# A change to a kernel

A Trainium2 kernel in raw Bass. Each change is traced through the code before it is run; then its result is given, and at the end why.

## The inputs

From the reference program:

~~~python
kernel_name = 'mk_gnn_ffn_d1_gnn_r8_0ea2b2'
~~~

The reference program's inputs, by name, type and shape:

~~~text
x: float32 [1250, 512]
src: int32 [20000]
dst: int32 [20000]
edge_attr_128: float32 [20000, 128]
L0_gnn_W1: float32 [512, 640]
L0_gnn_b1: float32 [512]
L0_gnn_W2: float32 [512, 512]
L0_gnn_b2: float32 [512]
L0_gnn_W_ih: float32 [1536, 512]
L0_gnn_W_hh: float32 [1536, 512]
L0_gnn_b_ih: float32 [1536]
L0_gnn_b_hh: float32 [1536]
L0_gnn_gamma: float32 [512]
L0_gnn_beta: float32 [512]
L0_gnn_run_mean: float32 [512]
L0_gnn_run_var: float32 [512]
L0_ffn_router_w1: float32 [128, 512]
L0_ffn_router_b1: float32 [128]
L0_ffn_router_w2: float32 [8, 128]
L0_ffn_router_b2: float32 [8]
L0_ffn_norm_s_w: float32 [512]
L0_ffn_norm_s_b: float32 [512]
L0_ffn_norm_t_w: float32 [512]
L0_ffn_norm_t_b: float32 [512]
L0_ffn_sp_in_w: float32 [4, 1536, 512]
L0_ffn_sp_in_b: float32 [4, 1536]
L0_ffn_sp_out_w: float32 [4, 512, 512]
L0_ffn_sp_out_b: float32 [4, 512]
L0_ffn_tq_w: float32 [4, 512, 512]
L0_ffn_tq_b: float32 [4, 512]
L0_ffn_tk_w: float32 [4, 512, 512]
L0_ffn_tk_b: float32 [4, 512]
L0_ffn_tv_w: float32 [4, 512, 512]
L0_ffn_tv_b: float32 [4, 512]
L0_ffn_tp_w: float32 [4, 512, 512]
L0_ffn_tp_b: float32 [4, 512]
L0_ffn_cross_in_w: float32 [1536, 512]
L0_ffn_cross_in_b: float32 [1536]
L0_ffn_cross_out_w: float32 [512, 512]
L0_ffn_cross_out_b: float32 [512]
L0_ffn_norm_mlp_w: float32 [512]
L0_ffn_norm_mlp_b: float32 [512]
L0_ffn_mlp_w1: float32 [2048, 512]
L0_ffn_mlp_b1: float32 [2048]
L0_ffn_mlp_w2: float32 [512, 2048]
L0_ffn_mlp_b2: float32 [512]
~~~

## The kernel

This version passes the check below. Parts that the changes do not touch are left out, as marked.

~~~python
from contextlib import ExitStack
import numpy as np
import concourse.bass as bass
from concourse import mybir
F32 = mybir.dt.float32
F16 = mybir.dt.float16
I32 = mybir.dt.int32
U32 = mybir.dt.uint32
ALU = mybir.AluOpType
ACT = mybir.ActivationFunctionType
AX = mybir.AxisListType
N = 1250
E = 20000
D = 512
ED = 128
P = 125
NT = N // P
ET = E // P
GE = 4
NG = ET // GE
GW = GE * P
KD = D // 128
H = 8
HD = D // H
FF = 4 * D
CH = [(0, 500), (500, 500), (1000, 250)]
PB = 2 * P
NC = len(CH)
SG = 64.0
SF = 16.0
EPS = 1e-5
QK_SCALE = HD ** -0.5
MASKED = -60000.0
MASK_GAIN = 2048.0
R32, R16 = 3, 5
AHEAD = 3
PAGE = 5160
EXPERTS = 4
VEC = {}
# ... lines 40 to 43 left out
NV = sum(n for _, n in VEC.values())
ROW = {"b1": 0, "b2": 1, "cv": 2, "cout": 3, "m2": 4}
def program(nc, a, out):
    ctx = ExitStack()
    with ctx:
        def sb(name, shape, dt):
            return ctx.enter_context(nc.sbuf_tensor(name, shape, dt))
        def sem(name):
            return ctx.enter_context(nc.semaphore(name))
        bank = [ctx.enter_context(nc.psum_tensor(f"bank{i}", [128, 512], F32)) for i in range(8)]
# ... lines 54 to 60 left out
        t32 = scratch[:, 0:1536].rearrange("p (c n) -> p c n", c=NC)
# ... lines 62 to 96 left out
        def vcol(name, i=0, n=1):
            at = VEC[name][0] + i
            return vec[:, bass.ds(at, n)]
        def rows(p):
            return page[p][0:P, 0:NT * D].rearrange("p (t d) -> p t d", t=NT)
        def cols(p):
            return page[p][:, 0:KD * N].rearrange("p (k n) -> p k n", k=KD)
        def split(p):
            return page[p][:, 0:KD * N].bitcast(F16).rearrange("p (s k n) -> p s k n", s=2, k=KD)
        def exps32(x, v, w):
            at = v % R32 * 500
            return page[x["p"]][0:P, at:at + w]
        def exps16(x, v, w, part):
            at = R32 * 500 + (2 * (v % R16) + part) * 250
            return page[x["p"]][0:P, at:at + 250].bitcast(F16)[:, 0:w]
        def values(x):
            return page[x["v"]][0:P, 0:NT * H * 129 // 2].bitcast(F16)
        def hidden(s, m, i, n0, w):
            return pages[:, 2 * s * PAGE:2 * s * PAGE + 8 * N].bitcast(F16)[:, bass.ds((4 * m + i) * N + n0, w)]
# ... lines 116 to 132 left out
        proj_d = nc.dram_tensor("proj_d", (N, D), F32, kind="Internal").ap()
        x1_d = nc.dram_tensor("x1_d", (P, NT * D), F32, kind="Internal").ap()
        xl_d = nc.dram_tensor("xl_d", (P, NT * D), F32, kind="Internal").ap()
        xt_d = nc.dram_tensor("xt_d", (128, KD * N), F32, kind="Internal").ap()
        win_d = nc.dram_tensor("win_d", (NG, 4), I32, kind="Internal").ap()
        in_ld = sem("in_ld")
        x_ld = sem("x_ld")
        pool_c = sem("pool_c")
        dve_c = sem("dve_c")
        link_s = sem("link_s")
# ... lines 143 to 146 left out
        f_mm = sem("f_mm")
        f_act = sem("f_act")
        f_lo = sem("f_lo")
# ... lines 150 to 210 left out
        F_TILES, T_TILES, LOWS = {}, {}, {}
        g = l = t = 0
        for name, kind, tiles, low in [
                ("hT", "F", KD * NC, 1), ("P", "T", NT, 0), ("aggT", "F", KD * NC, 1), ("M", "F", KD * NC, 1),
                ("r", "F", KD * NC, 0), ("z", "F", KD * NC, 0), ("n", "F", KD * NC, 0), ("x1", "T", NT, 0),
                ("xn", "F", KD * NC, 1), ("xt", "F", KD * NC, 1),
                ("sq", "F", KD * NC, 1), ("sk", "F", KD * NC, 1), ("sv", "T", NT, 0),
                ("so", "F", KD * NC, 1), ("cq", "F", KD * NC, 1),
# ... lines 219 to 231 left out
        def since(v, units, ring):
            return ring if v >= ring else v + units - max(w for w in range(units) if w % ring == v)
        def f_read(name):
            return F_TILES[name][1] + NC
        def f_split(name):
            return LOWS[name][1] + NC
        def t_read(name):
            return T_TILES[name][1] + 2
        UNITS = [("w1a", "w1T", None, 0, 0, KD, SG, "P"), ("w1b", "w1T", None, D, 0, 1, SG, "aggT"),
# ... lines 241 to 253 left out
        UNIT = {u[0]: i for i, u in enumerate(UNITS)}
        SLOT = {u[0]: i % 4 for i, u in enumerate(UNITS)}
        BEFORE = {u[0]: UNITS[i - 4][7] if i >= 4 else None for i, u in enumerate(UNITS)}
        SLOT.update(down0=4, down1=5, down2=SLOT["up0"], down3=SLOT["up1"])
        BEFORE.update(down0="co", down1="co", down2="up0", down3="up1")
        extra = page[7][:, 0:2 * KD * D].bitcast(F16).rearrange("p (u s k n) -> p u s k n", u=2, s=2, k=KD)
        def slot(name):
            i = SLOT[name]
            return slots[:, i] if i < 4 else extra[:, i - 4]
        CHUNKS = [(i, k) for i, u in enumerate(UNITS) for k in range(u[5])]
        SPLIT_AT = {}
        for n, (i, k) in enumerate(CHUNKS):
            SPLIT_AT[UNITS[i][0]] = n + 1
        FIRST_AFTER_EDGES = CHUNKS.index((UNIT["hhr"], 0))
        ATT = [dict(n="s", q=7, k=3, ring=2, v=6, o=4, p=1, causal=False),
# ... lines 269 to 285 left out
        def maximum_units(causal):
            if causal:
                return [[(t, k0, min(w, (t + 1) * P - k0), 0, (t + 1) * P - k0 <= w)]
                        for t in range(NT) for k0, w in CH if k0 < (t + 1) * P]
            return ([[(t, k0, w, 0, False)] for t in range(NT) for k0, w in CH[0:2]]
                    + [[(t + r, CH[2][0], PB, r * PB, False) for r in range(2)] for t in range(0, NT, 2)])
# ... lines 292 to 303 left out
        ATT_END = [dict(u=x["u0"] + len(x["units"]) * H, a=x["a0"] + len(x["maxima"]) * H, b=x["b0"] + NC * H)
                   for x in ATT]
        E_BANKS = (0, 1, 6, 7)
        S_BANKS, M_BANKS, O_BANKS = (0, 1, 7), (2, 5), (3, 4)
        def due(x, u, after, head, before):
            nu = len(x["units"])
            for e, c in sorted(x["ends"].items()):
                if e + after == u:
                    yield head, c
                elif e + after - nu == u and before:
                    yield before, c
        def head_loop(engine, body):
            body((0, 0, 0), None, (1, 0, 1))
            with engine.Fori(0, H // 2 - 1) as i:
                body((2 * i + 1, i, 1), (2 * i, i, 0), (2 * i + 2, i + 1, 0))
                body((2 * i + 2, i + 1, 0), (2 * i + 1, i, 1), (2 * i + 3, i + 1, 1))
            body((H - 1, H // 2 - 1, 1), (H - 2, H // 2 - 1, 0), None)
        def tail(x, steps):
            nu = len(x["units"])
            for u in range(nu, nu + 6):
                for after, step in steps:
                    for hd, c in due(x, u, after, (H - 1, H // 2 - 1, 1), None):
                        step(hd, c)
        def operands(x, par):
            return [page[x["ring"]][:, 0:KD * N].bitcast(F16)[:, (4 * par + j) * N:(4 * par + j + 1) * N]
                    for j in range(4)]
        block = ctx.enter_context(nc.Block())
        @block.sync
        def _(sp):
            for s, v in ((f_act, NC), (f_lo, NC), (t_ev, 2), (ea_lo, 2), (e_mm, GE), (e_sum, 2 * GE), (e_hi, 2),
                         (e_lo, 2), (a_mx, 2), (s_mm, NT), (s_add, NT), (v_lo, 1), (p_st[0], 16), (p_st[1], 16),
                         (s_exp, 3), (s_plo, R32), (s_pv, R16), (o_raw, 2), (o_norm, 1), (o_ev, 2)):
                sp.sem_inc(s, v)
            sp.dma_start(vec[:], a["vec"]).then_inc(in_ld, 16)
            sp.dma_start(srcs, a["src_pt"]).then_inc(in_ld, 16)
            sp.dma_start(dsts, a["dst_pt"]).then_inc(in_ld, 16)
            sp.dma_start(grp_i, a["dst_g"]).then_inc(in_ld, 16)
            sp.dma_start(rowb[:], a["rowv"][0:1, :].to_broadcast([P, D])).then_inc(row_ld, 16)
            def load_weights(first, last, pick):
                for n in range(first, last):
                    i, k = CHUNKS[n]
                    _, name, expert, r0, c0, _, _, _ = UNITS[i]
                    if n >= 4:
                        sp.wait_ge(w_split, n - 3)
                    src = a[name]
                    if expert:
                        src = src[bass.ds(pick[expert], 1), r0 + 128 * k:r0 + 128 * k + 128, c0:c0 + D]
                        src = src.rearrange("a p n -> (a p) n")
                    else:
                        src = src[r0 + 128 * k:r0 + 128 * k + 128, c0:c0 + D]
                    sp.dma_start(stage[:, n % 4, :], src).then_inc(w_ld[n % 4], 16)
            def load_operands(x, i, par):
                k_both, k_high, q_high, q_low = operands(x, par)
                def part(src, hi_lo):
                    return page[src][64 * par:64 * par + 64, 0:KD * N].bitcast(F16)[:, bass.ds(i * N + hi_lo * KD * N, N)]
                for dst, src in ((k_both[0:64, :], part(x["k"], 0)), (k_both[64:128, :], part(x["k"], 1)),
                                 (q_high[0:64, :], part(x["q"], 0)), (q_high[64:128, :], part(x["q"], 0))):
                    sp.dma_start(dst, src).then_inc(big_ld[par], 16)
                for dst, src in ((k_high[0:64, :], part(x["k"], 0)), (q_low[0:64, :], part(x["q"], 1))):
                    sp.dma_start(dst, src).then_inc(small_ld[par], 16)
            def attention_operands(a):
                x, nu = ATT[a], len(ATT[a]["units"])
                sp.wait_ge(f_lo, f_split(x["n"] + "k"))
                sp.wait_ge(f_act, f_read(x["n"] + "k"))
                if a == 0:
                    sp.wait_ge(sp_io, 48)
                load_operands(x, 0, 0)
                def head(hd, before, after):
                    if after:
                        sp.wait_ge(s_sc, x["u0"] + hd[0] * nu + 1)
                        load_operands(x, *after[1:])
                head_loop(sp, head)
# ... lines 376 to 380 left out
            for j in range(NT):
                sp.wait_ge(t_ev, T_TILES["P"][0] + j + 1 + 2)
                sp.dma_start(proj_d[j * P:(j + 1) * P, :], rowst[0:P, j % 2, :]).then_inc(p_st[j % 2], 16)
            sp.wait_ge(f_mm, F_TILES["hT"][1])
            with sp.Fori(0, NG // 2) as i:
                for s in range(2):
# ... lines 387 to 391 left out
            sp.wait_ge(agg_done, 1)
            sp.wait_ge(f_mm, F_TILES["aggT"][1])
            sp.dma_start(b2f, a["rowv"][ROW["b2"]:ROW["b2"] + 1, :].to_broadcast([NT, D])).then_inc(b2_ld, 16)
            sp.dma_start(rw1, a["rw1T"].rearrange("(k p) n -> p k n", p=128)).then_inc(rw_ld, 16)
# ... lines 396 to 426 left out
            for j in range(NT):
                sp.wait_ge(t_ev, T_TILES["down"][0] + j + 1 + 2)
                sp.dma_start(out[j * P:(j + 1) * P, :], rows(5)[:, j, :]).then_inc(o_st, 16)
            sp.wait_ge(o_st, 16 * NT)
        @block.gpsimd
        def _(pool):
            pool.memset(ident[:], 0.0).then_inc(pool_c, 1)
            pool.memset(blockdiag[:], 0.0).then_inc(pool_c, 1)
            pool.memset(tri, 1.0).then_inc(pool_c, 1)
            pool.iota(node_id[:], pattern=[[1, N]], base=0, channel_multiplier=0,
                      allow_small_or_imprecise_dtypes=True).then_inc(pool_c, 1)
            pool.wait_ge(pool_c, 4)
            pool.affine_select(out=ident[:], in_=ident[:], compare_op=ALU.not_equal, fill=1.0, base=0,
                               pattern=[[-1, 128]], channel_multiplier=1).then_inc(pool_c, 1)
            pool.affine_select(out=blockdiag[:], in_=blockdiag[:], compare_op=ALU.not_equal, fill=1.0, base=0,
                               pattern=[[-1, NT], [0, P]], channel_multiplier=1).then_inc(pool_c, 1)
            for o in range(2):
                pool.affine_select(out=tri[:, o, :], in_=tri[:, o, :], compare_op=ALU.is_ge, fill=0.0,
                                   base=-1 - o, pattern=[[1, NG]], channel_multiplier=-1).then_inc(pool_c, 1)
            def split_weights(first, last):
                for n in range(first, last):
                    i, k = CHUNKS[n]
                    scale = UNITS[i][6]
                    name = UNITS[i][0]
                    if k == 0 and BEFORE[name]:
                        was = BEFORE[name]
                        if was in F_TILES:
                            pool.wait_ge(f_mm, F_TILES[was][1])
                        elif was in T_TILES:
                            pool.wait_ge(t_mm, T_TILES[was][1])
                    pool.wait_ge(w_ld[n % 4], 16 * (n // 4 + 1))
                    pool.tensor_scalar(stage[:, n % 4, :], stage[:, n % 4, :], scale, 1.0,
                                       ALU.mult, ALU.mult).then_inc(w_sc, 1)
                    pool.wait_ge(w_sc, n + 1)
                    pool.tensor_copy(slot(name)[:, 0, k, :], stage[:, n % 4, :]).then_inc(w_hi, 1)
                    pool.wait_ge(w_hi, n + 1)
                    pool.tensor_tensor(slot(name)[:, 1, k, :], stage[:, n % 4, :], slot(name)[:, 0, k, :],
                                       ALU.subtract).then_inc(w_split, 1)
            split_weights(0, FIRST_AFTER_EDGES)
            for s in range(2):
                pool.wait_ge(p_st[s], 16 * NT // 2 + 16)
            pool.wait_ge(in_ld, 64)
            with pool.Fori(0, NG // 2) as i:
                for s in range(2):
                    pool.wait_ge(e_sum, (2 * i + s) * GE + GE)
                    pool.tensor_copy(idx_ring[:, s, :], srcs[:, bass.ds((2 * i + s) * GE, GE)]).then_inc(g_ix, 1)
                    pool.wait_ge(ea_hi, 2 * i + s + 1)
                    pool.wait_ge(g_ix, 2 * i + s + 1)
                    pool.tensor_tensor(eal[:, s, :], eas[:, s, :], eah[:, s, :], ALU.subtract).then_inc(ea_lo, 1)
                    for q in range(GE):
                        pool.indirect_dma_start(
                            gath[:, s * GE + q, :], None, proj_d,
                            bass.IndirectOffsetOnAxis(ap=idx_ring[:, s, q:q + 1], axis=0)).then_inc(g_ld[s * GE + q], 16)
            pool.wait_ge(e_lo, ET + 2)
            pool.memset(mask_s, 0.0).then_inc(pool_c, 1)
            pool.memset(mask_t, 0.0).then_inc(pool_c, 1)
            pool.wait_ge(pool_c, 10)
            pool.affine_select(out=mask_s, in_=mask_s, compare_op=ALU.is_ge, fill=MASKED, base=0,
                               pattern=[[1, P]], channel_multiplier=-1).then_inc(pool_c, 1)
            pool.affine_select(out=mask_t, in_=mask_t, compare_op=ALU.is_ge, fill=MASKED, base=0,
                               pattern=[[-1, P]], channel_multiplier=1).then_inc(pool_c, 1)
            split_weights(FIRST_AFTER_EDGES, len(CHUNKS))
        @block.tensor
        def _(pe):
            def f_gemm(name, units, start_waits):
# ... lines 492 to 494 left out
                    pe.wait_ge(w_split, SPLIT_AT[u[0]])
                g0 = F_TILES[name][0]
                with pe.Fori(0, KD) as i:
                    for c, (n0, w) in enumerate(CH):
                        pe.wait_ge(f_act, g0 + i * NC + c + 1)
                        todo = [(u, xp, s, r, k) for u, xp in units for k in range(KD)
                                for s, r in ((0, 0), (0, 1), (1, 0))]
                        for m, (u, xp, s, r, k) in enumerate(todo):
                            mm = pe.matmul(bank[c][:, 0:w], slot(u)[:, s, k, bass.ds(i * 128, 128)],
                                           split(xp)[:, r, k, n0:n0 + w], start=(m == 0), stop=(m == len(todo) - 1))
                        mm.then_inc(f_mm, 1)
            def f_transpose(name, src, start_waits):
                for s, v in start_waits:
                    pe.wait_ge(s, v)
                g0 = F_TILES[name][0]
                for k in range(KD):
                    for c, (n0, w) in enumerate(CH):
                        pe.wait_ge(f_act, g0 + k * NC + c + 1)
                        for q in range(w // P):
                            mm = pe.transpose(bank[c][:, q * P:(q + 1) * P],
                                              rows(src)[:, n0 // P + q, k * 128:(k + 1) * 128], ident[0:P, 0:P])
                        mm.then_inc(f_mm, 1)
            def t_gemm(name, pairs, start_waits):
                for s, v in start_waits:
                    pe.wait_ge(s, v)
                t0 = T_TILES[name][0]
                with pe.Fori(0, NT // 2) as i:
                    for b in range(2):
                        pe.wait_ge(t_ev, t0 + 2 * i + b + 1)
                        todo = [(x, u, k, s, r) for x, u in pairs for k in range(KD)
                                for s, r in ((0, 0), (0, 1), (1, 0))]
                        for m, (x, u, k, s, r) in enumerate(todo):
                            mm = pe.matmul(bank[3 + b][0:P, :], x(s, k, bass.ds((2 * i + b) * P, P)),
                                           slot(u)[:, r, k, :], start=(m == 0), stop=(m == len(todo) - 1))
                        mm.then_inc(t_mm, 1)
            def of(p):
                return lambda s, k, n: split(p)[:, s, k, n]
# ... lines 532 to 538 left out
            pe.wait_ge(w_split, SPLIT_AT["w1b"])
            pe.wait_ge(f_act, f_read("hT"))
            pe.wait_ge(dve_c, 1)
            pe.wait_ge(win_io, 32)
            def group(n0, s):
                pe.wait_ge(ea_lo, n0 + 1 + 2)
                for q in range(GE):
                    pe.wait_ge(e_sum, n0 * GE + q - GE + 1 + 2 * GE)
                    for m, (x, wt) in enumerate(((eah, 0), (eah, 1), (eal, 0))):
                        mm = pe.matmul(bank[E_BANKS[q]][0:P, :], x[:, s, q * P:(q + 1) * P],
                                       slot("w1b")[:, wt, 0, :], start=(m == 0), stop=(m == 2))
                    mm.then_inc(e_mm, 1)
# ... lines 551 to 575 left out
            f_transpose("aggT", 5, [])
            pe.wait_ge(f_lo, f_split("aggT"))
            pe.wait_ge(c_s, 1)
            pe.wait_ge(w_split, SPLIT_AT["w2"])
            g0 = F_TILES["M"][0]
            with pe.Fori(0, KD) as i:
                for c, (n0, w) in enumerate(CH):
                    pe.wait_ge(f_act, g0 + i * NC + c + 1)
                    for m, (s, r) in enumerate(((0, 0), (0, 1), (1, 0))):
                        pe.matmul(bank[c][:, 0:w], b2h[:, s, bass.ds(i * 128, 128)], cnth[:, r, n0:n0 + w],
                                  start=(m == 0), stop=False)
                    for k in range(KD):
                        for s, r in ((0, 0), (0, 1), (1, 0)):
                            mm = pe.matmul(bank[c][:, 0:w], slot("w2")[:, s, k, bass.ds(i * 128, 128)],
                                           split(4)[:, r, k, n0:n0 + w], start=False, stop=(k == KD - 1 and s == 1))
                    mm.then_inc(f_mm, 1)
            for gate in "rz":
                pe.wait_ge(w_split, SPLIT_AT["hh" + gate])
# ... lines 594 to 596 left out
            with pe.Fori(0, KD) as i:
                for c, (n0, w) in enumerate(CH):
                    pe.wait_ge(f_act, g0 + i * NC + c + 1)
                    for b, u, xp in ((0, "ihn", 5), (5, "hhn", 3)):
                        for k in range(KD):
                            for s, r in ((0, 0), (0, 1), (1, 0)):
                                mm = pe.matmul(bank[b + c][:, 0:w], slot(u)[:, s, k, bass.ds(i * 128, 128)],
                                               split(xp)[:, r, k, n0:n0 + w], start=(k == 0 and s == 0 and r == 0),
                                               stop=(k == KD - 1 and s == 1))
                    mm.then_inc(f_mm, 1)
            pe.wait_ge(n_new, KD)
            t0 = T_TILES["x1"][0]
# ... lines 609 to 629 left out
            def queries_keys(at, x):
                n = at["n"]
                pe.wait_ge(w_split, SPLIT_AT[n + "k" if n == "c" else n + "q"])
                pe.wait_ge(f_lo, f_split({"s": "xn", "t": "cq", "c": "to"}[n]))
                if n != "c":
                    f_gemm(n + "q", [(n + "q", x)], [])
                f_gemm(n + "k", [(n + "k", x)], [])
            def attention(a, x, source):
# ... lines 638 to 688 left out
                def big_loaded(i, par):
                    pe.wait_ge(big_ld[par], 64 * (4 * a + 1) + 64 * i)
                def small_loaded(i, par):
                    pe.wait_ge(small_ld[par], 32 * (4 * a + 1) + 32 * i)
                    pe.wait_ge(m_sh, 2 * (x["h0"] + 2 * i + par) + 2)
                def turn(h, par):
                    pe.wait_ge(m_all, x["h0"] + h + 1)
                    pe.transpose(bank[6][0:NT, 0:P], mx[:, par, :], ident[0:P, 0:P]).then_inc(m_t, 1)
                def turn_sums(hd, c):
                    n = x["b0"] + NC * hd[0] + c
                    pe.wait_ge(o_raw, n + 1 + 2)
                    pe.wait_ge(o_norm, n - 1 + 1 + 1)
                    for j in range(CH[c][1] // P):
                        mm = pe.matmul(bank[6][0:P, 504 + j:505 + j],
                                       oraw[HD:HD + 1, (hd[2] * NC + c) % 2, j * P:(j + 1) * P],
                                       ident[HD:HD + 1, HD:HD + 1], start=(j == 0), stop=(j == CH[c][1] // P - 1),
                                       skip_group_check=True)
                    mm.then_inc(o_den, 1)
                def spread(hd, c):
                    pe.wait_ge(o_rec, x["b0"] + NC * hd[0] + c + 1)
                    for j in range(CH[c][1] // P):
                        mm = pe.matmul(bank[6][HD:128, j * P:(j + 1) * P], rinv[:, j:j + 1].to_broadcast([P, HD]),
                                       ident[0:P, 0:P], start=(j == 0), stop=(j == CH[c][1] // P - 1),
                                       skip_group_check=True)
                    mm.then_inc(o_bc, 1)
# ... lines 714 to 736 left out
                for j in range(NT):
                    pe.wait_ge(t_ev, t0 + j + 1)
                    for k in range(KD):
                        for m, (p, r) in enumerate(((0, 0), (0, 1), (1, 0))):
# ... lines 741 to 744 left out
                    for e in x["first"][j]:
                        if e == 0:
                            pe.wait_ge(f_act, f_read(x["n"] + "k"))
                            big_loaded(0, 0)
                        maxima(0, 0, e)
# ... lines 750 to 758 left out
            def attention_over(k):
                return [(o_ev, ATT_END[k]["b"] + 2), (s_exp, ATT_END[k]["u"] + 3), (a_mx, ATT_END[k]["a"] + 2)]
# ... lines 761 to 777 left out
        def _(act):
            def f_tile(name, i, c, w, t_dst, hi_dst, func, scale, bias):
                g, lw = F_TILES[name][0] + i * NC + c, LOWS[name][0] + i * NC + c
                act.wait_ge(f_mm, g + 1)
                act.wait_ge(f_lo, lw + 1)
                act.activation(t_dst, bank[c][:, 0:w], func, bias=bias, scale=scale)
                act.activation(hi_dst, bank[c][:, 0:w], func, bias=bias, scale=scale).then_inc(f_act, 1)
            def f_evac(name, dst, scale, bias, func=ACT.Identity):
                with act.Fori(0, KD) as i:
                    for c, (n0, w) in enumerate(CH):
                        f_tile(name, i, c, w, t32[:, c, 0:w], dst(0, i, n0, w), func, scale, bias(i))
            def page_of(p):
                return lambda s, i, n0, w: page[p][:, 0:KD * N].bitcast(F16)[:, bass.ds(i * N + s * KD * N + n0, w)]
            def layer_norm_sd(k):
                act.wait_ge(ln_var, k)
                act.activation(rstd[:], rstd[:], ACT.Sqrt).then_inc(ln_sd, 1)
            def vecs(name):
                return lambda i: vcol(name, i)
            for j in range(NT):
                act.dma_start(rows(1)[:, j, :], a["x"][j * P:(j + 1) * P, :]).then_inc(x_ld, 16)
            act.wait_ge(ln_var, 1)
            act.activation(bns[:, 0, :], bns[:, 0, :], ACT.Sqrt)
            layer_norm_sd(1)
            for k in range(KD):
                for c, (n0, w) in enumerate(CH):
                    f_tile("hT", k, c, w, cols(2)[:, k, n0:n0 + w], split(3)[:, 0, k, n0:n0 + w], ACT.Identity, 1.0, 0.0)
            def attributes(n0, s, loads):
                act.wait_ge(ea_ld[s], 16 * loads)
                act.wait_ge(e_mm, n0 * GE)
                act.activation(eah[:, s, :], eas[:, s, :], ACT.Copy).then_inc(ea_hi, 1)
            def relus(n0, s):
                behind = act.value_load(win[:, bass.ds(n0 * 4 + 3, 1)], min_val=NT, max_val=NG * NT + NT)
                act.wait_ge(s_mm, behind)
                for q in range(GE):
                    n = n0 * GE + q
                    act.wait_ge(e_sum, n + 1 + 2 * GE)
                    act.activation(relu[:, s * GE + q, 0, :], esum[:, q % 2, :], ACT.Relu).then_inc(e_hi, 1)
            act.wait_ge(win_io, 32)
# ... lines 816 to 826 left out
            for gate, p, b in (("r", 6, 0), ("z", 7, KD)):
                with act.Fori(0, KD) as i:
                    for c, (n0, w) in enumerate(CH):
                        act.wait_ge(f_mm, F_TILES[gate][0] + i * NC + c + 1)
                        act.activation(page[p][:, bass.ds(i * N + n0, w)], bank[c][:, 0:w], ACT.Sigmoid,
                                       bias=bsum[:, bass.ds(i + b, 1)], scale=1.0 / SG).then_inc(f_act, 1)
            with act.Fori(0, KD) as i:
                for c, (n0, w) in enumerate(CH):
                    act.wait_ge(n_hr, i * NC + c + 1)
                    act.activation(page[4][:, bass.ds(i * N + n0, w)], t32[:, c, 0:w], ACT.Tanh,
                                   bias=vcol("b_ih", i + 2 * KD), scale=1.0 / SG).then_inc(f_act, 1)
            act.wait_ge(t_ev, t_read("x1"))
            act.dma_start(x1_d, page[1][0:P, 0:NT * D]).then_inc(sp_io, 16)
            layer_norm_sd(2)
            layer_norm_sd(3)
            act.wait_ge(ln_tile, NT)
            act.dma_start(xl_d, page[2][0:P, 0:NT * D]).then_inc(sp_io, 16)
            act.wait_ge(r_mm, 1)
            act.activation(rs[:, 0:KD], bank[7][:, 0:KD], ACT.Copy, scale=1.0 / N).then_inc(r_act, 1)
            act.wait_ge(r_mm, 2)
            act.activation(rs[:, 4:5], bank[7][:, 8:9], ACT.Gelu, bias=vcol("rb1")).then_inc(r_act, 1)
            for name, hi, w_, b_ in (("xn", 4, "ns_w", "ns_b"), ("xt", 5, "nt_w", "nt_b")):
                for k in range(KD):
                    for c, (n0, w) in enumerate(CH):
                        f_tile(name, k, c, w, t32[:, c, 0:w] if name == "xn" else cols(6)[:, k, n0:n0 + w],
                               split(hi)[:, 0, k, n0:n0 + w], ACT.Identity, vcol(w_, k), vcol(b_, k))
            act.wait_ge(f_act, f_read("xt"))
            act.dma_start(xt_d, page[6][:, 0:KD * N]).then_inc(sp_io, 16)
            def value_highs(x, a):
                t0 = T_TILES[x["n"] + "v"][0]
                with act.Fori(0, NT // 2) as i:
                    for b in range(2):
                        act.wait_ge(t_ev, t0 + 2 * i + b + 1 + 2)
                        act.activation(
                            values(x)[:, bass.ds((2 * i + b) * H * 129, H * 129)].rearrange(
                                "p (h c) -> p h c", h=H)[:, :, 0:HD],
                            rowst[0:P, b, :].rearrange("p (h c) -> p h c", h=H), ACT.Copy).then_inc(v_hi, 1)
            def exponentials(x):
                nu = len(x["units"])
                def exps(h, par, u):
                    n, v = x["u0"] + h * nu + u, par * nu + u
                    w = sum(piece[2] for piece in x["units"][u][1])
                    b = bank[S_BANKS[v % 3]]
                    act.wait_ge(s_sc, n + 1)
                    act.wait_ge(s_plo, n - since(v, 2 * nu, R32) + 1 + R32)
                    act.activation(exps32(x, v, w), b[0:P, 0:w], ACT.Exp, scale=QK_SCALE)
                    act.wait_ge(s_pv, n - since(v, 2 * nu, R16) + 1 + R16)
                    act.activation(exps16(x, v, w, 0), b[0:P, 0:w], ACT.Exp, scale=QK_SCALE).then_inc(s_exp, 1)
                def outputs(hd, c):
                    n, at = x["b0"] + NC * hd[0] + c, (hd[2] * NC + c) % 2
                    u = [e for e in x["ends"] if x["ends"][e] == c][0]
                    act.wait_ge(s_pv, x["u0"] + hd[0] * nu + u + 1 + R16)
                    act.wait_ge(o_norm, n - 2 + 1 + 1)
                    act.activation(oraw[:, at, 0:CH[c][1]], bank[O_BANKS[at]][0:HD + 1, 0:CH[c][1]],
                                   ACT.Copy).then_inc(o_raw, 1)
                def output_high(hd, c):
                    n, (n0, w) = x["b0"] + NC * hd[0] + c, CH[c]
                    at = slice(64 * hd[2], 64 * hd[2] + 64)
                    act.wait_ge(o_norm, n + 1 + 1)
                    act.activation(page[x["o"]][at, 0:KD * N].bitcast(F16)[:, bass.ds(hd[1] * N + n0, w)],
                                   onorm[at, 0:w], ACT.Copy).then_inc(o_hi, 1)
                def head(hd, before, after):
                    for u in range(nu):
                        if u + 2 < nu:
                            exps(hd[0], hd[2], u + 2)
                        elif after:
                            exps(after[0], after[2], u + 2 - nu)
                        for one in due(x, u, 0, hd, before):
                            outputs(*one)
                        for one in due(x, u, 4, hd, before):
                            output_high(*one)
# ... lines 898 to 917 left out
            with act.Fori(0, KD) as i:
                for c, (n0, w) in enumerate(CH):
                    act.wait_ge(to_sum, i * NC + c + 1)
                    act.activation(page_of(4)(0, i, n0, w), t32[:, c, 0:w], ACT.Identity,
                                   bias=vtp[:, bass.ds(i + 2 * KD, 1)]).then_inc(f_act, 1)
            x = ATT[2]
            act.wait_ge(f_mm, F_TILES["to"][1])
            act.dma_start(page[5][0:P, 0:NT * D], xl_d).then_inc(back, 16)
            f_evac("ck", page_of(1), 1.0 / SF, vecs("ck_b"))
# ... lines 927 to 940 left out
        def _(dve):
# ... lines 942 to 944 left out
            def link(ins):
                chain.k += 1
                ins.then_inc(link_s, 1)
                dve.wait_ge(link_s, chain.start + chain.k)
            def row_stats(j, src):
                return dve.bn_stats(stats[:, j, :], rows(src)[:, j, :])
            def layer_norm(k, src, dst, have_stats=False, tile_out=None):
                if not have_stats:
                    for j in range(NT):
                        last = row_stats(j, src)
                    link(last)
                for j in range(NT):
                    last = dve.bn_aggr(mv[:, j, :], stats[:, j, :])
                link(last)
                dve.tensor_scalar(rstd[:], mv[:, :, 1], EPS, None, ALU.add).then_inc(ln_var, 1)
                dve.wait_ge(ln_sd, k)
                link(dve.reciprocal(rstd[:], rstd[:]))
                for j in range(NT):
                    last = dve.tensor_scalar(rows(dst)[:, j, :], rows(src)[:, j, :], mv[:, j, 0:1], rstd[:, j:j + 1],
                                             ALU.subtract, ALU.mult)
                    if tile_out:
                        last.then_inc(ln_tile, 1)
                        tile_out(j)
                if tile_out:
                    dve.wait_ge(ln_tile, NT)
                else:
                    last.then_inc(ln_out, 1)
                    dve.wait_ge(ln_out, k - 1 if k > 1 else k)
            def low(name, i, c, w, t_src, hi_src, lo_dst):
                dve.wait_ge(f_act, F_TILES[name][0] + i * NC + c + 1 + NC)
                dve.tensor_tensor(lo_dst, t_src, hi_src, ALU.subtract).then_inc(f_lo, 1)
            def page_of(p):
                return lambda s, i, n0, w: page[p][:, 0:KD * N].bitcast(F16)[:, bass.ds(i * N + s * KD * N + n0, w)]
            def f_lows(name, dst):
                with dve.Fori(0, KD) as i:
                    for c, (n0, w) in enumerate(CH):
                        low(name, i, c, w, t32[:, c, 0:w], dst(0, i, n0, w), dst(1, i, n0, w))
            dve.memset(ones16[:], 1.0)
            dve.memset(ones32[:], 1.0)
            dve.memset(rows(5), 0.0)
            dve.memset(lg[:], -3e38)
            link(dve.memset(cnt[:], 0.0))
            dve.wait_ge(pool_c, 8)
            dve.tensor_scalar(gain16[:], ident[:], MASK_GAIN, None, ALU.mult).then_inc(dve_c, 1)
            dve.wait_ge(in_ld, 64)
            dve.tensor_tensor(bsum[:, 0:8], vec[:, VEC["b_ih"][0]:VEC["b_ih"][0] + 8],
                              vec[:, VEC["b_hh"][0]:VEC["b_hh"][0] + 8], ALU.add)
            dve.tensor_scalar(bsum[:, 8:12], vec[:, VEC["b_hh"][0] + 8:VEC["b_hh"][0] + 12], SG, None, ALU.mult)
            v0 = VEC["gamma"][0]
            dve.tensor_scalar(bns[:, 0, :], vec[:, v0 + 12:v0 + 16], EPS, None, ALU.add)
            dve.wait_ge(x_ld, 16 * NT)
            layer_norm(1, 1, 6)
            for k in range(KD):
                for c, (n0, w) in enumerate(CH):
                    low("hT", k, c, w, cols(2)[:, k, n0:n0 + w], split(3)[:, 0, k, n0:n0 + w],
                        split(3)[:, 1, k, n0:n0 + w])
            dve.tensor_copy(dstf, dsts)
            link(dve.tensor_copy(grp_f, grp_i))
            dve.tensor_reduce(gw[:, 0:1], grp_f, AX.X, ALU.min)
            link(dve.tensor_reduce(gw[:, 1:2], grp_f, AX.X, ALU.max))
            edges_of_tiles = node_id[0:NG, P:N:P]
            for q in range(2):
                last = dve.tensor_scalar(gw[:, 2 + 9 * q:11 + 9 * q], edges_of_tiles, gw[:, q:q + 1], None, ALU.is_le)
            link(last)
            for q in range(2):
                last = dve.tensor_reduce(gw[:, 21 + q:22 + q], gw[:, 2 + 9 * q:11 + 9 * q], AX.X, ALU.add)
            link(last)
            link(dve.tensor_scalar(gw[:, 23:24], gw[:, 22:23], 1.0, None, ALU.add))
            dve.tensor_tensor(gw[:, 20:21], gw[:, 23:24], gw[:, 21:22], ALU.subtract).then_inc(win_s, 1)
# ... lines 1014 to 1021 left out
            with dve.Fori(0, NT // 2) as i:
                for b in range(2):
                    dve.wait_ge(t_mm, t0 + 2 * i + b + 1)
                    dve.wait_ge(p_st[b], 16 * i + 16)
                    dve.scalar_tensor_tensor(out=rowst[0:P, b, :], in0=bank[3 + b][0:P, :], scalar=1.0 / SG,
                                             in1=rowb[:], op0=ALU.mult, op1=ALU.add).then_inc(t_ev, 1)
            def tiles(n0, s, gath_done):
                def relu_low(q):
                    dve.wait_ge(e_hi, n0 * GE + q + 1 + 2)
                    dve.scalar_tensor_tensor(out=relu[:, s * GE + q, 1, :], in0=esum[:, q % 2, :], scalar=0.0,
                                             in1=relu[:, s * GE + q, 0, :], op0=ALU.max,
                                             op1=ALU.subtract).then_inc(e_lo, 1)
                for q in range(GE):
# ... lines 1035 to 1038 left out
                    dve.scalar_tensor_tensor(out=esum[:, q % 2, :], in0=bank[E_BANKS[q]][0:P, :], scalar=1.0 / SG,
                                             in1=gath[:, s * GE + q, :], op0=ALU.mult, op1=ALU.add).then_inc(e_sum, 1)
                    dve.tensor_scalar(onehot[:, s * GE + q, :], node_id[:], dstf[:, bass.ds(n, 1)], None, ALU.is_equal)
                    if q >= 1:
                        relu_low(q - 1)
                relu_low(GE - 1)
            def windows(n0):
                first, end, number = (dve.value_load(win[:, bass.ds(n0 * 4 + c, 1)], min_val=lo, max_val=hi)
                                      for c, lo, hi in ((0, 0, NT - 1), (1, 1, NT), (2, 1, NG * NT + NT)))
                with dve.Fori(first, end) as j:
                    dve.wait_ge(s_mm, number + j + 1)
                    dve.wait_ge(s_add, number + j)
                    dve.tensor_tensor(page[5][0:P, bass.ds(j * D, D)], page[5][0:P, bass.ds(j * D, D)],
                                      bank[2][0:P, :], ALU.add)
                    dve.tensor_tensor(cnt[:, bass.ds(j, 1)], cnt[:, bass.ds(j, 1)], bank[5][0:P, 0:1],
                                      ALU.add).then_inc(s_add, 1)
            dve.wait_ge(win_io, 32)
            tiles(0, 0, 16)
# ... lines 1057 to 1080 left out
            def new_front(i, c, n0, w):
                dve.wait_ge(f_mm, F_TILES["n"][0] + i * NC + c + 1)
                r = page[6][:, bass.ds(i * N + n0, w)]
                link(dve.scalar_tensor_tensor(out=t32[:, c, 0:w], in0=bank[5 + c][:, 0:w],
                                              scalar=bsum[:, bass.ds(i + 8, 1)], in1=r, op0=ALU.add, op1=ALU.mult))
                dve.tensor_tensor(t32[:, c, 0:w], t32[:, c, 0:w], bank[c][:, 0:w], ALU.add).then_inc(n_hr, 1)
            def new_back(i):
                n, h, d, z = (page[p][:, bass.ds(i * N, N)] for p in (4, 2, 6, 7))
                dve.wait_ge(f_act, F_TILES["n"][0] + (i + 1) * NC + NC)
                link(dve.tensor_tensor(d, h, n, ALU.subtract))
                link(dve.tensor_tensor(d, d, z, ALU.mult))
                link(dve.tensor_tensor(d, d, n, ALU.add))
                link(dve.tensor_scalar(d, d, bns[:, 0, bass.ds(i, 1)], bns[:, 1, bass.ds(i, 1)], ALU.mult, ALU.add))
                dve.tensor_tensor(h, h, d, ALU.add).then_inc(n_new, 1)
            base = chain.start + chain.k
            links = NC + 4
            dve.wait_ge(f_act, f_read("z"))
            for c, (n0, w) in enumerate(CH):
                new_front(0, c, n0, w)
# ... lines 1100 to 1109 left out
            for j in range(NT + 1):
                if j < NT:
                    dve.wait_ge(t_mm, t0 + j + 1)
                    dve.tensor_tensor(rows(1)[:, j, :], rows(1)[:, j, :], bank[3 + j % 2][0:P, :],
                                      ALU.add).then_inc(t_ev, 1)
                if j:
                    dve.wait_ge(t_ev, t0 + j + 2)
                    last = row_stats(j - 1, 1)
            link(last)
            def next_stats(j):
                if j:
                    dve.wait_ge(ln_tile, j)
                    row_stats(j - 1, 2)
            layer_norm(2, 1, 2, True, next_stats)
            link(row_stats(NT - 1, 2))
            layer_norm(3, 2, 3, True)
            dve.wait_ge(r_mm, 3)
            link(dve.tensor_tensor(lg[:, 0:8], bank[7][0:1, 16:24], rb2[:], ALU.add))
            dve.tensor_copy(lg[:, 8:12], lg[:, 0:4])
            link(dve.tensor_copy(lg[:, 16:20], lg[:, 4:8]))
            dve.max(lg[:, 24:32], lg[:, 8:16])
            link(dve.max(lg[:, 32:40], lg[:, 16:24]))
            dve.max_index(choice[:, 0:8], lg[:, 24:32], lg[:, 8:16]).then_inc(r_ix, 1)
            dve.max_index(choice[:, 8:16], lg[:, 32:40], lg[:, 16:24]).then_inc(r_ix, 1)
            for name, p in (("xn", 4), ("xt", 5)):
                for k in range(KD):
                    for c, (n0, w) in enumerate(CH):
                        low(name, k, c, w, t32[:, c, 0:w] if name == "xn" else cols(6)[:, k, n0:n0 + w],
                            split(p)[:, 0, k, n0:n0 + w], split(p)[:, 1, k, n0:n0 + w])
            def values_out(x, a, maxima):
                t0 = T_TILES[x["n"] + "v"][0]
                dve.wait_ge(row_ld, 16 * (a + 2))
                dve.memset(values(x).rearrange("p (s c) -> p s c", c=129)[:, :, HD:HD + 1], 1.0)
                for par in range(2):
                    last = dve.memset(operands(x, par)[1][HD:HD + NT, :], 1.0 / QK_SCALE)
                last.then_inc(eight, 1)
                for j in range(NT):
                    dve.wait_ge(t_mm, t0 + j + 1)
                    dve.wait_ge(v_lo, a * NT + j - 2 + 1 + 1 if j >= 2 else a * NT + 1)
                    dve.scalar_tensor_tensor(out=rowst[0:P, j % 2, :], in0=bank[3 + j % 2][0:P, :], scalar=1.0 / SF,
                                             in1=rowb[:], op0=ALU.mult, op1=ALU.add).then_inc(t_ev, 1)
                    for e in x["first"][j]:
                        maxima(0, 0, e)
                    v = values(x)[:, j * H * 129:(j + 1) * H * 129].rearrange("p (h c) -> p h c", h=H)
                    dve.wait_ge(v_hi, a * NT + j + 1)
                    dve.wait_ge(t_ev, t0 + j + 1 + 2)
                    dve.tensor_tensor(v[:, :, HD + 1:2 * HD + 1], rowst[0:P, j % 2, :].rearrange("p (h c) -> p h c", h=H),
                                      v[:, :, 0:HD], ALU.subtract).then_inc(v_lo, 1)
            def attention(x, a):
                units, nu, nm = x["units"], len(x["units"]), len(x["maxima"])
                def prob_low(h, par, u):
                    n, v = x["u0"] + h * nu + u, par * nu + u
                    w = sum(piece[2] for piece in units[u][1])
                    dve.wait_ge(s_exp, n + 1 + 3)
                    dve.tensor_tensor(exps16(x, v, w, 1), exps32(x, v, w), exps16(x, v, w, 0),
                                      ALU.subtract).then_inc(s_plo, 1)
                def maxima(h, par, e):
                    pieces = x["maxima"][e]
                    t, k0, w, _, _ = pieces[0]
                    b = bank[M_BANKS[(par * nm + e) % 2]]
                    dve.wait_ge(a_mm, x["a0"] + h * nm + e + 1)
                    dve.tensor_reduce(mxs[:, par, t:t + len(pieces), k0 // 500],
                                      b[0:P, 0:len(pieces) * w].rearrange("p (a n) -> p a n", a=len(pieces)), AX.X,
                                      ALU.max).then_inc(a_mx, 1)
                def all_maxima(h, par):
                    dve.wait_ge(a_mx, x["a0"] + h * nm + nm + 2)
                    dve.tensor_reduce(mx[:, par, :], mxs[:, par, :, :], AX.X, ALU.max).then_inc(m_all, 1)
                def shifts(h, par, half):
                    t = slice(half * NT // 2, (half + 1) * NT // 2)
                    dve.wait_ge(m_t, x["h0"] + h + 1)
                    dve.scalar_tensor_tensor(
                        out=operands(x, par)[3][HD:HD + NT, :].rearrange("p (a b) -> p a b", a=NT)[:, t, :],
                        in0=bank[6][0:NT, 0:P].unsqueeze(1).to_broadcast([NT, NT // 2, P]), scalar=-QK_SCALE,
                        in1=blockdiag[:, t, :], op0=ALU.mult, op1=ALU.mult).then_inc(m_sh, 1)
                def invert(hd, c):
                    n = x["b0"] + NC * hd[0] + c
                    dve.wait_ge(o_den, n + 1)
                    dve.reciprocal(rinv[:, 0:CH[c][1] // P], bank[6][0:P, 504:504 + CH[c][1] // P]).then_inc(o_rec, 1)
                def normalise(hd, c):
                    n, w = x["b0"] + NC * hd[0] + c, CH[c][1]
                    at = slice(64 * hd[2], 64 * hd[2] + 64)
                    dve.wait_ge(o_bc, n + 1)
                    dve.wait_ge(o_ev, n - 1 + 1 + 2)
                    dve.tensor_tensor(onorm[at, 0:w], bank[6][HD:128, 0:w], oraw[0:HD, (hd[2] * NC + c) % 2, 0:w],
                                      ALU.mult).then_inc(o_norm, 1)
                def output_low(hd, c):
                    n, (n0, w) = x["b0"] + NC * hd[0] + c, CH[c]
                    at = slice(64 * hd[2], 64 * hd[2] + 64)
                    hi, lo = (page[x["o"]][at, 0:KD * N].bitcast(F16)[:, bass.ds(hd[1] * N + (p * KD * N + n0), w)]
                              for p in range(2))
                    dve.wait_ge(o_hi, n + 1)
                    dve.tensor_tensor(lo, onorm[at, 0:w], hi, ALU.subtract).then_inc(o_ev, 1)
                def head(hd, before, after):
                    h, _, par = hd
# ... lines 1204 to 1293 left out
def kernel(**inputs):
# ... lines 1295 to 1299 left out
    def fm(x):
        return x.reshape(-1, 128).T
    def fm4(x):
        return x.reshape(x.shape[0], -1, 128).transpose(0, 2, 1)
# ... lines 1304 to 1328 left out
    a = {k: nc.dram_tensor("in_" + k, x.shape, mybir.dt.from_np(x.dtype), kind="ExternalInput").ap()
         for k, x in arrays.items()}
    out = nc.dram_tensor("out", (N, D), F32, kind="ExternalOutput").ap()
# ... lines 1332 to 1336 left out
~~~

## The check

Each version is built for the chip and then run in the instruction-level simulator with its race detector on. The run must end, and the outputs must be finite and agree with the reference within bounds. A version can fail by a data race, a semaphore race, a deadlock, NaN or inf, wrong values, a read of memory that it has not written, or a refusal by the build. The simulator fills memory that was never written with NaN and refuses most reads of bytes that still belong to an earlier tile.

## Change 1, to the kernel above

~~~diff
--- before.py
+++ after.py
@@ -510,6 +510,8 @@
                 for k in range(KD):
                     for c, (n0, w) in enumerate(CH):
                         pe.wait_ge(f_act, g0 + k * NC + c + 1)
+                        if name == "xt":
+                            pe.wait_ge(f_lo, LOWS[name][0] + k * NC + c + 1)
                         for q in range(w // P):
                             mm = pe.transpose(bank[c][:, q * P:(q + 1) * P],
                                               rows(src)[:, n0 // P + q, k * 128:(k + 1) * 128], ident[0:P, 0:P])
@@ -845,12 +847,16 @@
             act.activation(rs[:, 0:KD], bank[7][:, 0:KD], ACT.Copy, scale=1.0 / N).then_inc(r_act, 1)
             act.wait_ge(r_mm, 2)
             act.activation(rs[:, 4:5], bank[7][:, 8:9], ACT.Gelu, bias=vcol("rb1")).then_inc(r_act, 1)
-            for name, hi, w_, b_ in (("xn", 4, "ns_w", "ns_b"), ("xt", 5, "nt_w", "nt_b")):
-                for k in range(KD):
-                    for c, (n0, w) in enumerate(CH):
-                        f_tile(name, k, c, w, t32[:, c, 0:w] if name == "xn" else cols(6)[:, k, n0:n0 + w],
-                               split(hi)[:, 0, k, n0:n0 + w], ACT.Identity, vcol(w_, k), vcol(b_, k))
-            act.wait_ge(f_act, f_read("xt"))
+            for k in range(KD):
+                for c, (n0, w) in enumerate(CH):
+                    f_tile("xn", k, c, w, t32[:, c, 0:w], split(4)[:, 0, k, n0:n0 + w], ACT.Identity,
+                           vcol("ns_w", k), vcol("ns_b", k))
+            for k in range(KD):
+                for c, (n0, w) in enumerate(CH):
+                    act.wait_ge(f_mm, F_TILES["xt"][0] + k * NC + c + 1)
+                    act.activation(split(5)[:, 0, k, n0:n0 + w], bank[c][:, 0:w], ACT.Identity,
+                                   bias=vcol("nt_b", k), scale=vcol("nt_w", k)).then_inc(f_act, 1)
+            act.wait_ge(f_lo, f_split("xt"))
             act.dma_start(xt_d, page[6][:, 0:KD * N]).then_inc(sp_io, 16)
             def value_highs(x, a):
                 t0 = T_TILES[x["n"] + "v"][0]
@@ -1131,11 +1137,16 @@
             link(dve.max(lg[:, 32:40], lg[:, 16:24]))
             dve.max_index(choice[:, 0:8], lg[:, 24:32], lg[:, 8:16]).then_inc(r_ix, 1)
             dve.max_index(choice[:, 8:16], lg[:, 32:40], lg[:, 16:24]).then_inc(r_ix, 1)
-            for name, p in (("xn", 4), ("xt", 5)):
-                for k in range(KD):
-                    for c, (n0, w) in enumerate(CH):
-                        low(name, k, c, w, t32[:, c, 0:w] if name == "xn" else cols(6)[:, k, n0:n0 + w],
-                            split(p)[:, 0, k, n0:n0 + w], split(p)[:, 1, k, n0:n0 + w])
+            for k in range(KD):
+                for c, (n0, w) in enumerate(CH):
+                    low("xn", k, c, w, t32[:, c, 0:w], split(4)[:, 0, k, n0:n0 + w], split(4)[:, 1, k, n0:n0 + w])
+            for k in range(KD):
+                for c, (n0, w) in enumerate(CH):
+                    dve.wait_ge(f_mm, F_TILES["xt"][0] + k * NC + c + 1)
+                    link(dve.tensor_scalar(cols(6)[:, k, n0:n0 + w], bank[c][:, 0:w], vcol("nt_w", k),
+                                           vcol("nt_b", k), ALU.mult, ALU.add))
+                    low("xt", k, c, w, cols(6)[:, k, n0:n0 + w], split(5)[:, 0, k, n0:n0 + w],
+                        split(5)[:, 1, k, n0:n0 + w])
             def values_out(x, a, maxima):
                 t0 = T_TILES[x["n"] + "v"][0]
                 dve.wait_ge(row_ld, 16 * (a + 2))
~~~

### Trace

1. The diff, hunk by hunk.
 - Tensor, `f_transpose`: for `"xt"` only, an added wait on `f_lo` per tile, ahead of transposes into `bank[c]`, c = 0..2.
 - Scalar: the joint xn/xt loop is split. xn keeps `f_tile`. xt now waits on `f_mm` only, writes the high half `split(5)[:, 0]` from `bank[c]`, and increments `f_act`. The wait before the `xt_d` DMA changes from `f_act` to `f_lo`.
 - Vector: xn lows are unchanged. For xt, a wait on `f_mm`, a `tensor_scalar` from `bank[c]` to `cols(6)` under `link`, then `low`.

2. Numbers. With 12 tiles per F entry, the table gives hT 0-11, aggT 12-23, M 24-35, r 36-47, z 48-59, n 60-71, xn 72-83, xt 84-95, sq from 96. Lows count hT 0-11, aggT 12-23, M 24-35, xn 36-47, xt 48-59, sq from 60. Both `f_act` and `f_lo` start at NC = 3 through `sp.sem_inc`.

3. Added wait on the tensor engine: does it cover the vector reads of the preceding use of each bank? At k=0, c=0 it needs `f_lo` >= 49, which is 3 + 46, so xn lows through 45 are done (xn tile 9, bank 0). At k=2, c=1 it needs 48+7+1 = 56 = 3 + 53, so xt lows 48..52 are done, including xt tile 4 (bank 1). At k=3, c=2 it needs 60 = 3 + 57, so lows 48..56 are done, xt tile 8 (bank 2). Inside the xt transposes, each bank's vector read is complete before it is overwritten: `link` waits for the `tensor_scalar`, and only then does `low` increment `f_lo`. The distance holds, but it ends at xt tile 8. Tiles 9, 10 and 11 are waited for by no xt transpose.

4. Deadlock inside the xt loop? The tensor engine at tile m needs the low of tile m-3. That low needs `f_act` for tile m-3, and the scalar engine needs only `f_mm` for it. `f_mm` for m-3 is already issued. No cycle appears here.

5. Scalar hunk. The removed `f_lo` wait in `f_tile` protected the fp32 staging destination. The new xt instruction writes no staging, and each `split(5)` high slice is written once in this loop. The `xt_d` DMA reads all of page 6, now written by the vector engine. `f_split("xt")` is 60 + 3 = 63, so every xt low is done, and each follows the linked write of its `cols(6)` slice. The DMA is covered.

6. Vector hunk, operands. `bank[c][:, 0:w]` is one PSUM tensor input; the two scalars `vcol("nt_w", k)` and `vcol("nt_b", k)` are per-partition columns of the same `vec` tile, loaded under `in_ld` 64, which the vector engine waited for early. The output is SBUF. The form matches `tensor_scalar(d, d, ..., ALU.mult, ALU.add)` with column scalars and is legal. `w` is at most 500 fp32, inside one bank.

7. Do the values agree? The scalar engine produces fp16(scale*in+bias) with a fused rounding; the vector engine produces the same quantity with two fp32 roundings. The low half is the fp32 value minus that high half, so high plus low still reconstructs it to about fp32 precision. No wrong value arises from this.

8. `link` counts. The 12 new links are in unrolled Python loops, and each waits for `chain.start + chain.k` after adding one. Later counts move with `chain.k`. No printed line outside the vector engine waits on `link_s`; some vector lines are left out and are not guessed at.

9. Page 6 before the new writes: its last printed use is `new_back`, where the vector engine itself reads and writes `d`, and `n_new` is incremented after it. The tensor engine waits for `n_new` >= KD before x1, whose results the vector engine later waits for. The earlier use is ordered.

10. Two readers of one bank. For xt tile 84 both engines wait for `f_mm` >= 85. Scalar then reads `bank[0]` for the high half, and vector reads `bank[0]` for `cols(6)`. Nothing orders these two: vector waits for `f_act` only inside `low`, after its `tensor_scalar`. The Trainium skill's PSUM page states that ScalarE and VectorE accessing one bank and quadrant at once collide, reads against reads included, with wrong data. Before the change only the scalar engine read these banks for xt. This is a PSUM bank conflict on the chip; whether the simulator reports read against read is not stated.

11. The next user of banks 0..2 after xt. `queries_keys` for attention "s" waits for `w_split` and `f_lo` >= `f_split("xn")` = 48 + 3 = 51, which says nothing about xt. It calls `f_gemm("sq", ..., [])` with no start waits; part of `f_gemm` is left out, but its loop is printed. At i=0, c=0 it waits `f_act` >= 96 + 1 = 97. With the initial 3, that is 94 scalar tiles, so tile 93 = xt tile 9 is done on the scalar engine. It then writes `bank[0]` with `start=(m == 0)`.

12. Is the vector read of `bank[0]` for xt tile 9 ordered before that write? It would need `f_lo` >= 3 + 58 = 61 (low 57), or `link_s`. The largest printed `f_lo` wait on the tensor engine by then is 60, from step 3, which reaches low 56 only. `w_split` comes from GPSIMD splitting weights and carries no vector completion for xt. `f_act` for tile 93 comes from the scalar engine's own read, which now waits only for `f_mm`. The same gap holds at c=1 (xt tile 10, `f_act` 98) and c=2 (xt tile 11, `f_act` 99). In the old version the scalar engine did both reads and the second incremented `f_act`, so this wait covered all reads of the bank.

13. Could the vector read still be ordered by the sq evacuation? `f_tile` for sq waits `f_lo` >= 61, but on the scalar engine and after the sq matmuls, so it does not hold the first writes. From i=1 onward `f_act` passes through that evacuation, so the exposed writes are the three at i=0.

14. Forecast. The addresses, counts, values and DMA wait close. Two unordered pairs remain, both on PSUM: the tensor engine writing `bank[0..2]` for sq against the vector engine's `tensor_scalar` reads of xt tiles 9 to 11, and the scalar and vector reads of one bank for every xt tile. The second is met earlier in program order if the checker counts read against read; the first is an ordinary read/write race with no ordering wait in the printed code. Either gives a data race, with wrong values only as a later consequence.

Verdict before the run: it fails with a data race (chance of passing: 5 in 100).

### Result

The version failed with a data race.

~~~text
PsumBankConflict: PSUM bank conflict (core 0): DVE READ(bank0) and the earlier Activation READ(bank0) both use PSUM bank 0, partitions 0-31, and nothing orders them: the earlier instruction is Activation instruction #351 and engine DVE is only synchronized with Activation instructions through #350.
Prior Instruction I-25642 : ACT Activation wait:S[f_mm]>=85 out=[dt.float16@pages_set+41280:[[72240, 128], [1, 500]]] in=[dt.float32@bank0_set:[[512, 128], [1, 500]], dt.float32@vec_set+52:[[89, 128], [1, 1]], dt.float32@vec_set+48:[[89, 128], [1, 1]], 0] func=ActivationFunctionType.Identity  update:S[f_act]++1
Current Instruction I-33737 : DVE TensorScalarPtr wait:S[f_mm]>=85 out=[dt.float32@pages_set+25800:[[36120, 128], [1, 500]]] in=[dt.float32@bank0_set:[[512, 128], [1, 500]], dt.float32@vec_set+48:[[89, 128], [1, 1]], dt.float32@vec_set+52:[[89, 128], [1, 1]]] op0=AluOpType.mult reverse0=False op1=AluOpType.add reverse1=False apply_transpose=False is_tensor_scalar_addr=False is_scalar_tensor_tensor=False is_tensor_tensor_scan=False negate_second_output=False  update:S[link_s]++1
~~~

## Trying a fix

Step 10 found this: Activation #351 and DVE I-33737 both read bank0 behind only f_mm>=85, while DVE is synchronized through #350. DVE needs the tile's f_act count before `tensor_scalar`. Steps 11 and 12 give the second gap: the sq matmuls need f_lo>=63.

~~~diff
--- before.py
+++ after.py
@@ -633,5 +633,5 @@
                 n = at["n"]
                 pe.wait_ge(w_split, SPLIT_AT[n + "k" if n == "c" else n + "q"])
-                pe.wait_ge(f_lo, f_split({"s": "xn", "t": "cq", "c": "to"}[n]))
+                pe.wait_ge(f_lo, f_split({"s": "xt", "t": "cq", "c": "to"}[n]))
                 if n != "c":
                     f_gemm(n + "q", [(n + "q", x)], [])
@@ -1144,4 +1144,5 @@
                 for c, (n0, w) in enumerate(CH):
                     dve.wait_ge(f_mm, F_TILES["xt"][0] + k * NC + c + 1)
+                    dve.wait_ge(f_act, F_TILES["xt"][0] + k * NC + c + 1 + NC)
                     link(dve.tensor_scalar(cols(6)[:, k, n0:n0 + w], bank[c][:, 0:w], vcol("nt_w", k),
                                            vcol("nt_b", k), ALU.mult, ALU.add))
~~~

For xt tile 84 the vector engine now waits for `f_act` >= 88, so its read follows the scalar read; each `f_lo` increment then covers both reads. The sq matmuls wait for 63, which covers tiles 9 to 11 and the 51 of xn. No cycle appears, since xt lows need only xt transposes and scalar reads. The remaining risk is a left-out line that uses banks 0 to 2 or page 6 between xt and sq. Chance of passing: 88 in 100.

The patched version passed the check.

The passing run confirms that the added `f_act` wait orders the two reads of each xt bank; the patched version was not run on a chip. The patch cures the fault and keeps the vector engine's own fp32 copy, but gives up the overlap of the two reads of a tile. No version was run with the `f_act` wait and without the `f_lo` hunk, so no run shows that the hunk is needed; the need comes from the printed counts. One wait for 63 also holds the first sq write, for which 61 would do.

## Why change 1 failed

The rule that decides the case is in the Trainium skill's PSUM page: two engines may not use one bank and quadrant at once, reads against reads included. Before the change `f_tile` made both copies of an xt tile on the scalar engine, and the vector engine's `low` read only SBUF.

A chip would be harmed when the reads overlap, which one shared wait value invites: that page measured scalar reads against vector reads raising the collision error, with mostly wrong data.

The trace in hindsight. Step 10 decided it and named the reported pair. One false statement, in step 5: the removed wait "protected the fp32 staging destination". For xt each `cols(6)` slice is written once in the loop, so that wait guarded no reuse of staging; the verdict does not depend on it.

The doubt in step 10 is settled: the check does report read against read. No run showed the second fault, of steps 11 and 12, and it rests partly on left-out lines of `f_gemm` and `UNITS`. The patched version closes that gap in the printed code by waiting for every xt low before the sq matmuls.

To carry over. When a change lets a second engine use a PSUM bank and quadrant that another engine also uses, reads included, look for waits, direct or through a third engine, that put one use after the other. A wait on the matmul count that both engines share puts both reads after the matmul but does not order them against each other.
